# A change to a kernel

A Trainium2 kernel in Tile for eight cores. Each change is traced through the code before it is run; then its result is given, and at the end why.

## The inputs

From the reference program:

~~~python
kernel_name = 'mk_conv_attn_hybrid_d2_conv_nhwc96_b0d37e'
~~~

The reference program's inputs, by name, type and shape, before any split over the cores:

~~~text
x: bfloat16 [4, 64, 64, 96]
L0_conv_ln_gamma: bfloat16 [96]
L0_conv_ln_beta: bfloat16 [96]
L0_conv_W_in: bfloat16 [96, 4896]
L0_conv_b_in: bfloat16 [4896]
L0_conv_W_out: bfloat16 [96, 96]
L0_conv_b_out: bfloat16 [96]
L1_attn_Wqkv: bfloat16 [96, 288]
L1_attn_bqkv: bfloat16 [288]
L1_attn_Wff: bfloat16 [96, 96]
L1_attn_bff: bfloat16 [96]
L1_ffn_W1: bfloat16 [384, 96]
L1_ffn_b1: bfloat16 [384]
L1_ffn_W2: bfloat16 [96, 384]
L1_ffn_b2: bfloat16 [96]
~~~

## The kernel

This version passes the check below.

~~~python
import numpy as np
import ml_dtypes
import concourse.bass as bass
from concourse import mybir
from concourse.libnrt import get_dma_mask_from_physical, logical_to_physical_core_id
from concourse.libnrt import PhysicalAddress
BF = mybir.dt.bfloat16
F32 = mybir.dt.float32
F16 = mybir.dt.float16
U16 = mybir.dt.uint16
AL = mybir.AluOpType
AF = mybir.ActivationFunctionType
ET = mybir.EngineType
LNEXP = "natural_log_exp_and_others"
SIGMOID = "sigmoid_and_others"
NU = 24
PLAN = ((0, 2, 0, 0, 128), (2, 4, 1, 0, 128), (4, 6, 2, 0, 128), (6, 7, 3, 0, 64), (7, 8, 3, 64, 64))
ONE_BF2 = float(np.array([1, 1], ml_dtypes.bfloat16).view(np.float32)[0])
ONE_HF2 = float(np.array([1, 1], np.float16).view(np.float32)[0])
C = 96
H = 48
T = 4096
CH = 512
NCH = T // CH
NG = 4
GRP = 512
MAGIC = float(3 * 2 ** 30)
def input_shard_spec():
    return {"x": (("core_a", "core_b"), None, None, None)}
def _tables():
    bf = np.zeros((128, 128 + 144 + 96 + 96 + 64 + 96 + 64 * 12), np.float32)
    off = {}
    pos = 0
    def put(name, arr):
        nonlocal pos
        off[name] = (pos, arr.shape[0], arr.shape[1])
        bf[: arr.shape[0], pos:pos + arr.shape[1]] = arr
        pos += arr.shape[1]
    put("ident", np.eye(128, dtype=np.float32))
    ind = np.zeros((128, 144), np.float32)
    for cg in range(3):
        for p in range(128):
            ind[p, cg * 48 + cg * 16 + p // 8] = 1.0
    put("ind", ind)
    j = -1.0 / 96.0
    jhi = float(np.float32(j).astype(ml_dtypes.bfloat16))
    put("jhi", np.full((96, 96), jhi, np.float32))
    put("jlo", np.full((96, 96), j - jhi, np.float32))
    oh = np.zeros((96, 64), np.float32)
    for k in range(8):
        oh[:, k * 8 + k] = 1.0
    put("oh", oh)
    hm = np.zeros((96, 96), np.float32)
    for h in range(6):
        hm[h * 16:(h + 1) * 16, h * 16:(h + 1) * 16] = 16.0
    put("hm", hm)
    sel = np.zeros((8, 8 * 96), np.float32)
    for k in range(8):
        sel[k, k * 96:(k + 1) * 96] = 1.0
    put("sel", sel)
    f = np.zeros((96, 288), np.float32)
    f[:, 0:96] = np.eye(96) - 1.0 / 96.0
    for c in range(96):
        g = c // 3
        f[g * 3:(g + 1) * 3, 96 + c] = 1.0 / 3.0
    f[:, 192:288] = np.eye(96)
    return bf.astype(ml_dtypes.bfloat16), off, f
def kernel(tc, ins, outs):
    nc = tc.nc
    out = outs[0]
    x = ins["x"]
    tab, off, ftab = _tables()
    tab_d = nc.inline_tensor(tab, name="tab_bf")
    ftab_d = nc.inline_tensor(ftab, name="tab_f32")
    one_d = (nc.inline_tensor(np.ones((1, T), ml_dtypes.bfloat16), name="one_bf"),
             nc.inline_tensor(np.ones((1, T), np.float16), name="one_hf"))
    W_in, b_in = ins["L0_conv_W_in"], ins["L0_conv_b_in"]
    with (
        tc.sbuf_pool(name="const", bufs=1) as cp,
        tc.sbuf_pool(name="work", bufs=2) as wp,
    ):
        yo = cp.tile([H, NG * GRP], BF, name="yo")
        s1o = cp.tile([C, C], BF, name="s1o")
        gath = [cp.tile([128, 8, 384], BF, name="gath%d" % g) for g in range(NG)]
        with tc.manual_schedule():
            work = body(nc, tc, ins, out, x, tab, off, tab_d, ftab_d, one_d, W_in, b_in,
                        cp, wp, yo, s1o, gath)
            next(work)
            with tc.collective(
                replica_groups=[list(range(8))],
                shared_outs=[yo[:], s1o[:], *[g[:] for g in gath]],
                sems=6 + NG,
            ) as cc:
                try:
                    work.send(cc)
                except StopIteration:
                    pass
def peer(arm, rank):
    logical = arm.logical - arm.logical % 8 + rank
    phys = logical_to_physical_core_id(logical, arm.node_id_4)
    pa = PhysicalAddress.from_phys(phys, node_id=arm.node_id_4)
    return pa, get_dma_mask_from_physical(arm.pa.phys, phys)
def body(nc, tc, ins, out, x, tab, off, tab_d, ftab_d, one_d, W_in, b_in,
         cp, wp, yo, s1o, gath):
    nc.scalar.preload_act_table_set(LNEXP)
    ones = cp.tile([128, 512], BF, name="ones")
    nc.vector.memset(ones[:].bitcast(F32), ONE_BF2)
    tabs = cp.tile([128, tab.shape[1]], BF, name="tabs")
    nc.sync.dma_start(out=tabs[:, 0:128], in_=tab_d[:, 0:128])
    xt = cp.tile([128, 8, 4, C], BF, name="xt")
    xv = x.rearrange("b h w c -> (b h w) c").rearrange("(m p j) c -> p m j c", p=128, j=4)
    for i, eng in enumerate((nc.scalar, nc.sync, nc.scalar, nc.sync)):
        eng.dma_start(out=xt[:, 2 * i:2 * i + 2], in_=xv[:, 2 * i:2 * i + 2])
    nc.scalar.dma_start(out=tabs[:, 128:], in_=tab_d[:, 128:])
    ftabs = cp.tile([C, 288], F32, name="ftabs")
    nc.gpsimd.dma_start(out=ftabs[:], in_=ftab_d[:, :])
    gamb = cp.tile([C, 1], BF, name="gamb")
    nc.gpsimd.dma_start(out=gamb[:], in_=ins["L0_conv_ln_gamma"].rearrange("(n o) -> n o", o=1))
    betab = cp.tile([C, 1], BF, name="betab")
    nc.gpsimd.dma_start(out=betab[:], in_=ins["L0_conv_ln_beta"].rearrange("(n o) -> n o", o=1))
    def K(name):
        o, r, n = off[name]
        return tabs[0:r, o:o + n]
    ident = K("ident")
    i96 = ident[0:C, 0:C]
    hb_sp = nc.sync.partition_id() % 2
    hb_pe = nc.tensor.partition_id() % 2
    NW = 3 * H + 3 * 768
    W = cp.tile([C + 1, NW], BF, name="W")
    Wn = cp.tile([128, NW], F16, name="Wn")
    nc.vector.memset(Wn[C:128, :].bitcast(F32), 0.0)
    b_in2 = b_in.rearrange("(o n) -> o n", o=1)
    big_in = W_in[:, 3 * C:].rearrange("c (k n) -> c k n", k=3)
    big_b = b_in2[:, 3 * C:].rearrange("c (k n) -> c k n", k=3)
    for base, dst in ((2 * C, 0), (0, H)):
        nc.sync.dma_start(out=W[0:C, dst:dst + H], in_=W_in[:, bass.ds(hb_sp * H + base, H)])
        nc.sync.dma_start(out=W[C:C + 1, dst:dst + H], in_=b_in2[:, bass.ds(hb_sp * H + base, H)])
    Wv = W[:, 3 * H:].rearrange("c (k n) -> c k n", k=3)
    nc.sync.dma_start(out=Wv[0:C], in_=big_in[:, :, bass.ds(hb_sp * 768, 768)])
    nc.sync.dma_start(out=Wv[C:C + 1], in_=big_b[:, :, bass.ds(hb_sp * 768, 768)])
    nc.sync.dma_start(out=W[0:C, 2 * H:3 * H], in_=W_in[:, bass.ds(hb_sp * H + C, H)])
    nc.sync.dma_start(out=W[C:C + 1, 2 * H:3 * H], in_=b_in2[:, bass.ds(hb_sp * H + C, H)])
    AO, BO, CO = 3 * H, 3 * H + 768, 3 * H + 1536
    xT = cp.tile([128, T], BF, name="xT")
    xn = cp.tile([128, T], F16, name="xn")
    nc.vector.memset(xT[C:128, :].bitcast(F32), ONE_BF2)
    ua = cp.tile([128, NG * GRP], BF, name="ua")
    w1 = cp.tile([128, 3, C], BF, name="w1")
    nc.gpsimd.dma_start(out=w1[:], in_=ins["L1_ffn_W1"].rearrange("(b p) c -> p b c", p=128))
    w2 = cp.tile([C, 384], BF, name="w2")
    nc.gpsimd.dma_start(out=w2[:], in_=ins["L1_ffn_W2"][:, :])
    b1 = cp.tile([128, 3, 1], BF, name="b1")
    nc.gpsimd.dma_start(out=b1[:], in_=ins["L1_ffn_b1"].rearrange("(b p o) -> p b o", p=128, o=1))
    b2 = cp.tile([128, C], BF, name="b2")
    nc.gpsimd.dma_start(out=b2[:], in_=ins["L1_ffn_b2"].rearrange("(o n) -> o n", o=1).to_broadcast([128, C]))
    Ib = cp.tile([128, C], BF, name="Ib")
    nc.vector.memset(Ib[C:128, :], 0.0)
    nc.gpsimd.dma_start(out=Ib[0:C, :], in_=tab_d[0:C, 0:C])
    nc.gpsimd.dma_start(out=Ib[C:C + 1, :], in_=ins["L0_conv_b_out"].rearrange("(o n) -> o n", o=1))
    Wqkv = cp.tile([128, 288], BF, name="Wqkv")
    nc.vector.memset(Wqkv[C:128, :], 0.0)
    nc.gpsimd.dma_start(out=Wqkv[0:C, :], in_=ins["L1_attn_Wqkv"][:, :])
    nc.gpsimd.dma_start(out=Wqkv[C:C + 1, :], in_=ins["L1_attn_bqkv"].rearrange("(o n) -> o n", o=1))
    Wff = cp.tile([C, C], BF, name="Wff")
    nc.gpsimd.dma_start(out=Wff[:], in_=ins["L1_attn_Wff"][:, :])
    bff = cp.tile([1, C], BF, name="bff")
    nc.gpsimd.dma_start(out=bff[:], in_=ins["L1_attn_bff"].rearrange("(o n) -> o n", o=1))
    nc.gpsimd.memset(xn[C:128, :].bitcast(F32), ONE_HF2)
    nc.gpsimd.memset(ua[C:128, :].bitcast(F32), ONE_BF2)
    for g in gath:
        nc.gpsimd.memset(g[:].rearrange("p a b -> p (a b)").bitcast(F32), 0.0)
    cc = yield
    Wo = cp.tile([H, 2, C], BF, name="Wo")
    nc.sync.dma_start(out=Wo[:, 0, :], in_=ins["L0_conv_W_out"][bass.ds(hb_sp * H, H), :])
    nc.sync.dma_start(out=Wo[:, 1, :], in_=ins["L0_conv_W_out"][bass.ds(H - hb_sp * H, H), :])
    eps = cp.tile([128, 2], F32, name="eps")
    nc.vector.memset(eps[:, 0:1], 1e-5)
    nc.vector.memset(eps[:, 1:2], 1e-3)
    du = cp.tile([C, T + 1], F16, name="du")
    nc.vector.memset(du[:, 0:1], 0.0)
    gd = cp.tile([H, T], F16, name="gd")
    ysb = [cp.tile([H, 2, 4 * p[4]], BF, name="ysb%d" % i) for i, p in enumerate(PLAN)]
    xo = cp.tile([128, NG * GRP], BF, name="xo")
    t_tok = cp.tile([128, NG, 4, C], F32, name="t_tok")
    u_tok = [cp.tile([128, PLAN[i][4] // 32, C + 1], BF, name="u_tok%d" % i) for i in range(len(PLAN))]
    for u in u_tok:
        nc.gpsimd.memset(u[:, :, C:C + 1], 1.0)
    M = cp.tile([128, C], BF, name="M")
    nc.vector.memset(M[C:128, :], 0.0)
    W1T = cp.tile([C, 3, 128], F16, name="W1T")
    W2T = cp.tile([128, 3, C], F16, name="W2T")
    b1f = cp.tile([128, 3], F32, name="b1f")
    b2h = cp.tile([128, C], F16, name="b2h")
    WqT = cp.tile([C, C + 1], BF, name="WqT")
    s1 = cp.tile([C, C], BF, name="s1")
    n1 = cp.tile([C, C], BF, name="n1")
    e97 = cp.tile([1, C + 1], BF, name="e97")
    nc.vector.memset(e97[:], 0.0)
    nc.vector.memset(e97[:, C:C + 1], 1.0)
    def q_mul(ap16):
        u = ap16.bitcast(U16)
        nc.vector.tensor_scalar(u, u, MAGIC, MAGIC, AL.add, AL.subtract)
    def moments(src, name):
        n = src.shape[1]
        bs = wp.tile([128, n, 6], F32, name=name + "b")
        mv = wp.tile([128, n, 2], F32, name=name + "m")
        for q in range(n):
            nc.vector.bn_stats(bs[:, q, :], src[:, q, :])
        for q in range(n):
            nc.vector.bn_aggr(mv[:, q, :], bs[:, q, :])
        return mv
    def rstd(mv, name):
        n = mv.shape[1]
        lv = wp.tile([128, n], F32, name=name + "l")
        nc.scalar.activation(lv[:], mv[:, :, 1], AF.Ln, bias=eps[:, 0:1])
        r = wp.tile([128, n], F32, name=name + "r")
        nc.scalar.activation(r[:], lv[:], AF.Exp, scale=-0.5)
        return r
    def center(dst, src, mv, r):
        for q in range(src.shape[1]):
            nc.vector.tensor_scalar(dst[:, q, :], src[:, q, :], mv[:, q, 0:1], r[:, q:q + 1], AL.subtract, AL.mult)
    idh = cp.tile([128, 128], F16, name="idh")
    nc.gpsimd.tensor_copy(idh[:], ident)
    Gs = cp.tile([C + 1, C + 1], F16, name="Gs")
    Hs = cp.tile([C + 1, C], BF, name="Hs")
    with (
        tc.psum_pool(name="psb", bufs=2) as psb,
        tc.psum_pool(name="psm", bufs=1) as psm,
    ):
        scan_phase(**{k: v for k, v in locals().items()})
    with tc.psum_pool(name="pst", bufs=1) as pst:
        tail_phase(**{k: v for k, v in locals().items() if k not in ("psb", "psm")})
def scan_phase(nc, tc, cc, ins, cp, wp, psb, psm, yo, s1o, xt, K, ident, i96, hb_pe, W, AO, BO, CO,
               gamb, betab, Wn, NW, Wo, Ib, Wqkv, Wff, bff, w1, w2, b1, b2, eps, ones, xT, xn, ua, du, gd, ysb, xo, t_tok, u_tok,
               M, W1T, W2T, b1f, b2h, WqT, s1, n1, e97, q_mul, moments, rstd, center, Gs, Hs, ftabs, hb_sp, **_):
    def big(shape, dt, name):
        return psb.tile(shape, dt, name=name, tag="big")
    def misc(shape, name, dt=F32):
        return psm.tile(shape, dt, name=name, tag="misc", bufs=2)
    def warm(n):
        p = misc([128, CH], "warm")
        for _ in range(n):
            nc.tensor.matmul(p[:], ones[:, 0:128], ones[:], start=True, stop=True)
    fold = cp.tile([C + 1, C + 1], F16, name="fold")
    gamf = cp.tile([C, 1], F32, name="gamf")
    nc.vector.memset(fold[C:C + 1, :], 0.0)
    nc.vector.memset(fold[C:C + 1, C:C + 1], 1.0)
    sv = cp.tile([C, 1], F32, name="sv")
    cen = cp.tile([128, C], F16, name="cen")
    nc.vector.memset(cen[C:128, :], 0.0)
    nc.vector.tensor_copy(cen[0:C, :], ftabs[:, 0:96])
    nc.vector.tensor_copy(gamf[:], gamb[:])
    nc.vector.tensor_scalar(fold[0:C, 0:C], ftabs[:, 0:96], gamf[:], None, AL.mult)
    nc.vector.tensor_copy(fold[0:C, C:C + 1], betab[:])
    warm(7)
    bst = cp.tile([C, 8, 6], F32, name="bst")
    for m in range(8):
        tp = big([C, 4, 128], BF, "tp") if m % 2 else misc([C, 4, 128], "tp", BF)
        for j in range(4):
            nc.tensor.transpose(tp[:, j, :], xt[:, m, j, :], ident)
        nc.vector.bn_stats(bst[:, m, :], tp[:].rearrange("c j p -> c (j p)"))
        nc.scalar.copy(xT[0:C, m * CH:(m + 1) * CH].rearrange("c (p j) -> c j p", j=4), tp[:])
    nc.sync.dma_start(out=xo[:].rearrange("c (k h w) -> c k h w", h=1, w=256),
                      in_=xT[:].rearrange("c (k h w) -> c k h w", h=2, w=256)[:, :, bass.ds(hb_sp, 1), :])
    folded = []
    def fold_mm(i):
        e0, e1 = i * CH, min(NW, (i + 1) * CH)
        q = misc([C + 1, CH], "wfold") if i % 3 < 2 else psm.tile([C + 1, CH], F32, name="wfy", tag="y", bufs=1)
        nc.tensor.matmul(q[:, 0:e1 - e0], fold[:], W[:, e0:e1], start=True, stop=True)
        folded.append((Wn[0:C + 1, e0:e1], q[:, 0:e1 - e0]))
    st = cp.tile([C, 8], F32, name="st")
    gs = psm.tile([C, 2], F32, name="gs", tag="kv", bufs=1)
    fold_mm(0)
    warm(4)
    nc.scalar.copy(*folded[0])
    nc.vector.bn_aggr(st[:, 0:2], bst[:].rearrange("c a b -> c (a b)"))
    nc.vector.scalar_tensor_tensor(st[:, 1:2], st[:, 0:1], st[:, 0:1], st[:, 1:2], AL.mult, AL.add)
    nc.tensor.matmul(gs[:], ftabs[:, 96:192], st[:, 0:2], start=True, stop=True)
    nc.vector.tensor_copy(st[:, 2:4], gs[:])
    nc.vector.scalar_tensor_tensor(st[:, 4:5], st[:, 2:3], st[:, 2:3], st[:, 3:4], AL.mult, AL.subtract)
    nc.scalar.activation(st[:, 5:6], st[:, 4:5], AF.Ln, bias=eps[0:C, 0:1], scale=-1.0)
    nc.scalar.activation(sv[:], st[:, 5:6], AF.Exp, scale=-0.5)
    for i in (1, 2):
        fold_mm(i)
    warm(5)
    nc.vector.tensor_copy(*folded[1])
    for i in range(4):
        sl = slice(2 * i * CH, (2 * i + 2) * CH)
        nc.vector.tensor_scalar(xn[0:C, sl], xT[0:C, sl], st[:, 2:3], sv[:], AL.subtract, AL.mult)
    sel = K("sel").rearrange("p (a b) -> p a b", a=8)
    oh = K("oh").rearrange("p (a b) -> p a b", a=8)
    vs = psm.tile([8, CH], F32, name="vs", tag="kv", bufs=1)
    sqs = []
    def square_sum(i):
        for j in range(2):
            m = 2 * i + j
            nc.tensor.matmul(vs[:], oh[:, m, :], sqs[i][:, j, :], start=(m == 0), stop=(m == 7))
    for i in range(4):
        zp = big([C, 2, CH], F32, "zp")
        for j in range(2):
            m = 2 * i + j
            nc.tensor.matmul(zp[:, j, :], cen[:], xn[:, m * CH:(m + 1) * CH], start=True, stop=True)
        sq = wp.tile([C, 2, CH], BF, name="sq")
        if i == 2:
            zs = wp.tile([C, 2, CH], F16, name="zs", bufs=1)
            nc.vector.tensor_copy(zs[:], zp[:])
            nc.vector.tensor_tensor(sq[:], zs[:], zs[:], AL.mult)
        else:
            nc.scalar.activation(sq[:], zp[:], AF.Square)
        sqs.append(sq)
        if i == 1:
            nc.vector.tensor_copy(*folded[2])
            fold_mm(3)
            warm(1)
        elif i == 2:
            fold_mm(4)
        if i:
            square_sum(i - 1)
    warm(1)
    square_sum(3)
    warm(6)
    lv = wp.tile([8, CH], F32, name="lv", bufs=1)
    nc.scalar.activation(lv[:], vs[:], AF.Ln, bias=eps[0:8, 1:2], scale=1.0 / 96.0)
    rf = wp.tile([8, CH], F16, name="rf", bufs=1)
    nc.scalar.activation(rf[:], lv[:], AF.Exp, scale=-0.5)
    nc.scalar.preload_act_table_set(SIGMOID)
    nc.vector.tensor_copy(*folded[3])
    nc.vector.tensor_copy(*folded[4])
    w1h = cp.tile([128, 3, C], F16, name="w1h")
    w1b = cp.tile([128, 3, C], BF, name="w1b")
    w2h = cp.tile([C, 384], F16, name="w2h")
    w2b = cp.tile([C, 384], BF, name="w2b")
    b1h = cp.tile([128, 3], F16, name="b1h")
    for h_, o_ in ((w1h[:], w1[:]), (w2h[:], w2[:]), (b1h[:], b1[:, :, 0]), (b2h[:], b2[:])):
        nc.vector.tensor_copy(h_, o_)
    for h_ in (w1h, w2h, b1h, b2h):
        q_mul(h_[:])
    nc.vector.tensor_copy(w1b[:], w1h[:])
    nc.vector.tensor_copy(w2b[:], w2h[:])
    nc.vector.tensor_copy(b1f[:], b1h[:])
    def weights(b):
        tp = misc([C, 128], "tw1", BF)
        nc.tensor.transpose(tp[:], w1b[:, b, :], ident)
        tp2 = misc([128, C], "tw2", BF)
        nc.tensor.transpose(tp2[:], w2b[:, b * 128:(b + 1) * 128], i96)
        yield
        nc.scalar.copy(W1T[:, b, :], tp[:])
        nc.scalar.copy(W2T[:, b, :], tp2[:])
    def wq():
        tq = misc([C, C + 1], "tq", BF)
        nc.tensor.transpose(tq[:], Wqkv[0:C + 1, 0:C], ident[0:C + 1, 0:C + 1])
        yield
        nc.scalar.copy(WqT[:], tq[:])
    def scale(m):
        sl = slice(m * CH, (m + 1) * CH)
        rb = misc([C, CH], "rb") if m % 4 not in (2, 3) else psm.tile([C, CH], F32, name="rb", tag=("y", "kv")[m % 4 - 2], bufs=1)
        nc.tensor.matmul(rb[:], sel[:, m, :], rf[:], start=True, stop=True)
        yield
        nc.vector.tensor_tensor(xn[0:C, sl], xn[0:C, sl], rb[:], AL.mult)
    def delta(m):
        sl = slice(m * CH, (m + 1) * CH)
        dup = misc([C, CH], "dup")
        nc.tensor.matmul(dup[:], Wn[:, 0:C], xn[:, sl], start=True, stop=True)
        yield
        nc.scalar.copy(du[:, m * CH + 1:(m + 1) * CH + 1], dup[:])
    def gate(m):
        sl = slice(m * CH, (m + 1) * CH)
        gp = misc([H, CH], "gp")
        nc.tensor.matmul(gp[:], Wn[:, C:C + H], xn[:, sl], start=True, stop=True)
        yield
        gsb[m] = wp.tile([H, CH], F16, name="gsb")
        nc.scalar.activation(gsb[m][:], gp[:], AF.Sigmoid)
    def gate_mul(m):
        yield
        sl = slice(m * CH, (m + 1) * CH)
        nc.vector.tensor_tensor(gd[:, sl], gsb[m][:], du[0:H, m * CH + 1:(m + 1) * CH + 1], AL.mult)
    rows, gsb = {}, {}
    def spread(m):
        yield
        c0 = m * CH
        dbc = wp.tile([128, 3, CH], F16, name="dbc")
        ubc = wp.tile([128, 3, CH], F16, name="ubc")
        for cg in range(3):
            nc.sync.dma_start(out=dbc[:, cg, :],
                              in_=du[cg * 16:(cg + 1) * 16, c0:c0 + CH].rearrange("(a o) t -> a o t", o=1).to_broadcast([16, 8, CH]))
            nc.sync.dma_start(out=ubc[:, cg, :],
                              in_=du[H + cg * 16:H + (cg + 1) * 16, c0 + 1:c0 + 1 + CH].rearrange("(a o) t -> a o t", o=1).to_broadcast([16, 8, CH]))
        rows[m] = dbc, ubc
    ind = K("ind").rearrange("p (a b) -> p a b", a=3)
    a_s, b_s, c_s, ap_, bp_, g_, cg_, yp_ = ({} for _ in range(8))
    groups = ((AO, "pa", a_s, 3), (BO, "pb", b_s, 3), (CO, "pc", c_s, 4))
    def proj(k, which):
        m, cg = divmod(k, 3)
        c0 = m * CH
        for base, name, dst, bufs in groups[which]:
            p = big([128, 2, CH], F32, name)
            for sh in range(2):
                o = base + cg * 256 + sh
                nc.tensor.matmul(p[:, sh, :], Wn[:, o:o + 255:2], xn[:, c0:c0 + CH], start=True, stop=True)
            dst[k] = wp.tile([128, 2, CH], F16, name=name + "s", bufs=bufs)
            nc.scalar.copy(dst[k][:], p[:])
    def mul_a(k):
        m, cg = divmod(k, 3)
        ap_[k] = wp.tile([128, 2, CH], F16, name="ap_")
        nc.vector.tensor_tensor(ap_[k][:], a_s.pop(k)[:], rows[m][0][:, cg:cg + 1, :].to_broadcast([128, 2, CH]), AL.mult)
    def mul_b(k, eng=nc.gpsimd):
        m, cg = divmod(k, 3)
        bp_[k] = wp.tile([128, 2, CH], F16, name="bp_", bufs=3)
        eng.tensor_tensor(bp_[k][:], b_s.pop(k)[:], rows[m][1][:, cg:cg + 1, :].to_broadcast([128, 2, CH]), AL.mult)
    def scan(k, sh):
        if sh == 0:
            g_[k] = wp.tile([128, 2, CH], BF, name="g%d" % (k % 3))
        init = 0.0 if k < 3 else g_[k - 3][:, sh, CH - 1:CH]
        nc.vector.tensor_tensor_scan(g_[k][:, sh, :], ap_[k][:, sh, :], bp_[k][:, sh, :], init, AL.mult, AL.add)
    def mul_c(k, sh=None):
        if sh is not None:
            if sh == 0:
                cg_[k] = wp.tile([128, 2, CH], BF, name="cgp", bufs=4)
            nc.vector.tensor_tensor(cg_[k][:, sh, :], c_s[k][:, sh, :], g_[k][:, sh, :], AL.mult)
            return
        cg_[k] = wp.tile([128, 2, CH], BF, name="cgp", bufs=4)
        eng = nc.vector if k % 3 == 0 or k >= NU - 2 else nc.gpsimd
        eng.tensor_tensor(cg_[k][:], c_s.pop(k)[:], g_[k][:], AL.mult)
    def total(k):
        m, cg = divmod(k, 3)
        if cg == 0:
            yp_[m] = psm.tile([H, CH], F32, name="yp", tag="y", bufs=1)
        for sh in range(2):
            nc.tensor.matmul(yp_[m][:], ind[:, cg, :], cg_[k][:, sh, :],
                             start=(cg == 0 and sh == 0), stop=(cg == 2 and sh == 1))
    def finish(m):
        c0 = m * CH
        i = next(i for i, p in enumerate(PLAN) if p[0] <= m < p[1])
        o = (m - PLAN[i][0]) * 256
        nc.vector.tensor_tensor(ysb[i][:, :, o:o + 256],
                                yp_[m][:].rearrange("c (h w) -> c h w", h=2),
                                gd[:, c0:c0 + CH].rearrange("c (h w) -> c h w", h=2), AL.mult)
    def send(i):
        yield
        k0, k1 = PLAN[i][0:2]
        for arm in tc.SwitchCoreId([ET.Pool], n=128):
            r = arm.logical % 8
            pa, mask = peer(arm, r ^ 1)
            cc.remote_dma(yo[:, k0 * 256:k1 * 256], ysb[i][:, 1 - r % 2, :], remote_sem=cc.sems[i],
                          pid=pa.pnc, routing_id=pa.rid, dma_engine_mask=mask)
    def arrive(i):
        yield
        k0, k1 = PLAN[i][0:2]
        cc.wait_inc(cc.sems[i], 16, acquire=[yo[:, k0 * 256:k1 * 256]])
    gram = [None]
    parts = {}
    def post_sum(i):
        k0, k1, grp, p0, rows = PLAN[i]
        n = rows // 32
        tp = parts[i, "tp"] = misc([128, n, C], "tps")
        for q in range(n):
            c0, c1 = k0 * 256 + q, k1 * 256
            nc.tensor.matmul(tp[:, q, :], xo[:, c0:c1:n], Ib[:], start=True, stop=False)
            nc.tensor.matmul(tp[:, q, :], ysb[i][:, bass.ds(hb_pe, 1), q::n], Wo[:, 0, :], start=False, stop=False)
            nc.tensor.matmul(tp[:, q, :], yo[:, c0:c1:n], Wo[:, 1, :], start=False, stop=True)
        yield
        parts[i, "mv"] = moments(tp, "pu%d" % n)
        if n == 4:
            nc.scalar.copy(t_tok[:, grp], tp[:])
        else:
            th = wp.tile([128, n, C], F32, name="th")
            nc.scalar.copy(th[:], tp[:])
            nc.sync.dma_start(out=t_tok[p0:p0 + rows, grp].rearrange("p (e q) c -> p e (q c)", e=2),
                              in_=th[:].rearrange("p q c -> p (q c)"))
    def post_rstd(i):
        yield
        parts[i, "r"] = rstd(parts[i, "mv"], "pu%d" % (PLAN[i][4] // 32))
    def post_norm(i):
        yield
        center(u_tok[i][:, :, 0:C], parts[i, "tp"], parts[i, "mv"], parts[i, "r"])
    def post_bias(i):
        yield
        mv, r = parts[i, "mv"], parts[i, "r"]
        parts[i, "b"] = b = wp.tile([128, 4], F32, name="nmr")
        nc.vector.scalar_tensor_tensor(b[:], mv[:, :, 0], -1.0, r[:], AL.mult, AL.mult)
    def post_scale(i):
        yield
        for q in range(4):
            nc.scalar.activation(u_tok[i][:, q, 0:C], parts[i, "tp"][:, q, :], AF.Identity,
                                 bias=parts[i, "b"][:, q:q + 1], scale=parts[i, "r"][:, q:q + 1])
    def post_gram(i):
        if gram[0] is None:
            gram[0] = psm.tile([C + 1, C + 1], F32, name="gram", tag="kv", bufs=1)
        n = PLAN[i][4] // 32
        for q in range(n):
            nc.tensor.matmul(gram[0][:], u_tok[i][:, q, :], u_tok[i][:, q, :],
                             start=(i == 0 and q == 0), stop=(i == len(PLAN) - 1 and q == n - 1))
        yield
    def post_turn(i):
        grp, p0, n = PLAN[i][2:]
        ut = misc([C, n // 32, 128], "ut", BF)
        for q in range(n // 32):
            nc.tensor.transpose(ut[:, q, :], u_tok[i][:, q, 0:C], ident)
        yield
        dst = ua[0:C, grp * GRP:(grp + 1) * GRP].rearrange("c (q p) -> c q p", q=4)
        if n == 128:
            nc.scalar.copy(dst, ut[:])
        else:
            for e in range(2):
                nc.scalar.copy(dst[:, 2 * e:2 * e + 2, p0:p0 + n], ut[:, :, e::2])
    jobs = {}
    def at(slot, fn, *args):
        jobs.setdefault(slot, []).append((fn, args))
    def table():
        yield
        nc.scalar.preload_act_table_set(LNEXP)
    for m in range(2, 8):
        at(2 * m - 3, delta, m)
        at(3 * m - 3, spread, m)
    for m, slot in enumerate((2, 4, 6, 8, 10, 11, 12, 12)):
        at(slot, gate, m)
        at(slot + 1, gate_mul, m)
    at(13, table)
    for b in range(3):
        at(20 + b // 2, weights, b)
    at(21, wq)
    late = (send, arrive, post_sum, post_rstd, post_norm, post_gram, post_turn)
    early = (send, arrive, post_sum, post_rstd, post_bias, post_scale, post_gram, post_turn)
    for i, slots in enumerate(((10, 11, 12, 13, 14, 15, 16, 17), (14, 15, 16, 17, 18, 19, 20, 21),
                               (20, 21, 22, 23, 23, 24, 25), (22, 22, 23, 24, 24, 25), (23, 24, 25, 26, 27, 28))):
        for s, fn in zip(slots, early if i < 2 else late):
            at(s, fn, i)
    def run(fn, *args):
        for _ in fn(*args):
            pass
    heads = [scale(m) for m in range(8)]
    for m in (0, 1):
        next(heads[m])
    next(heads[0], None)
    run(delta, 0)
    for m in (2, 3):
        next(heads[m])
    for m in (1, 2, 3):
        next(heads[m], None)
    run(spread, 0)
    proj(0, slice(0, 2))
    next(heads[4])
    next(heads[4], None)
    run(delta, 1)
    run(spread, 1)
    proj(0, slice(2, 3))
    proj(1, slice(0, 2))
    for m in (6, 7, 5):
        next(heads[m])
    proj(1, slice(2, 3))
    mul_a(0)
    mul_b(0, nc.vector)
    last = max(jobs)
    sums = {}
    for j in range(NU - 2):
        sums.setdefault(min(j + 3, max(j + 2, NU - 2)), []).append(j)
    NEED = {"weights": 2}
    NEED.update(dict.fromkeys(("gate_mul", "post_bias", "post_scale", "spread", "send", "arrive", "post_rstd", "post_norm", "post_gram", "table"), 0))
    for k in range(last + 1):
        if k + 2 < NU:
            proj(k + 2, slice(0, 1))
        for j in sums.get(k, ()):
            total(j)
        now = []
        for fn, args in jobs.get(k, ()):
            need = NEED.get(fn.__name__, 1)
            while now and sum(n for _, n in now) + need > 2:
                next(now.pop(0)[0], None)
            job = fn(*args)
            next(job, None)
            now.append((job, need))
        if k + 2 < NU:
            proj(k + 2, slice(1, 3))
        if k < NU:
            scan(k, 0)
        if k < 2:
            for m in ((6, 7), (5,))[k]:
                next(heads[m], None)
        if k + 1 < NU:
            mul_b(k + 1, nc.vector if k == 0 else nc.gpsimd)
            mul_a(k + 1)
        if k == NU - 1:
            mul_c(k - 1)
            total(k - 1)
            mul_c(k, 0)
        if k < NU:
            scan(k, 1)
        if 0 <= k - 1 < NU - 2:
            mul_c(k - 1)
        for j in sums.get(k, ()):
            if j % 3 == 2:
                finish(j // 3)
        if k == NU - 1:
            mul_c(k, 1)
            total(k)
            finish(7)
        for job, _ in now:
            next(job, None)
    nc.scalar.mul(Gs[:], gram[0][:], 1.0 / 64.0)
    hp = misc([C + 1, C], "hp")
    nc.tensor.matmul(hp[:], Gs[:], Wqkv[0:C + 1, C:2 * C], start=True, stop=True)
    nc.scalar.copy(Hs[:], hp[:])
    sp = misc([C, C], "sp")
    nc.tensor.matmul(sp[:], Wqkv[0:C + 1, 2 * C:3 * C], Hs[:], start=True, stop=True)
    nc.vector.tensor_tensor(s1[:], sp[:], K("hm"), AL.mult)
    for arm in tc.SwitchCoreId([ET.Pool], n=128):
        pa, mask = peer(arm, (arm.logical % 8) ^ 1)
        cc.remote_dma(s1o[:], s1[:], remote_sem=cc.sems[5], pid=pa.pnc, routing_id=pa.rid, dma_engine_mask=mask)
    for i in (3, 4):
        run(post_turn, i)
    cc.wait_inc(cc.sems[5], 16, acquire=[s1o[:]])
    n1p = misc([C, C], "n1p")
    nc.tensor.matmul(n1p[:], s1[:], Wff[:], start=True, stop=False)
    nc.tensor.matmul(n1p[:], s1o[:], Wff[:], start=False, stop=True)
    nc.vector.tensor_copy(n1[:], n1p[:])
    mp = misc([C + 1, C], "mp")
    nc.tensor.matmul(mp[:], WqT[:], n1[:], start=True, stop=False)
    nc.tensor.matmul(mp[:], e97[:], bff[:], start=False, stop=True)
    nc.vector.tensor_copy(M[0:C + 1, :], mp[:])
def tail_phase(nc, tc, cc, out, cp, wp, pst, gath, t_tok, ua, M, W1T, W2T, b1f, b2h, idh,
               q_mul, moments, rstd, center, **_):
    ov = out.rearrange("b h w c -> b (h w c)").rearrange("b (k h q e) -> b k h q e", k=8, h=2, q=64)
    def group(grp):
        hold = {}
        def attend():
            t2p = pst.tile([128, 4, C], F32, name="t2p", bufs=2)
            for q in range(4):
                o = grp * GRP + q * 128
                nc.tensor.matmul(t2p[:, q, :], ua[:, o:o + 128], M[:], start=True, stop=True)
            t2 = hold["t2"] = wp.tile([128, 4, C], F32, name="t2", bufs=4)
            nc.vector.tensor_tensor(t2[:], t2p[:], t_tok[:, grp], AL.add)
            hold["mv"] = moments(t2, "fu")
        def normal():
            r = rstd(hold["mv"], "fu")
            xk = hold["xk"] = wp.tile([128, 4, C], F16, name="xk")
            center(xk, hold["t2"], hold["mv"], r)
            q_mul(xk[:])
        def turn():
            xp = pst.tile([C, 4, 128], F16, name="xp")
            for q in range(4):
                nc.tensor.transpose(xp[:, q, :], hold["xk"][:, q, :], idh[:])
            hold["xq"] = wp.tile([C, GRP], F16, name="xq")
            nc.scalar.copy(hold["xq"][:].rearrange("c (q p) -> c q p", q=4), xp[:])
        def hidden():
            h1 = wp.tile([128, 3, GRP], F16, name="h1", tag="ubc")
            h2 = hold["h2"] = wp.tile([128, 3, GRP], F16, name="h2", tag="dbc")
            for b in range(3):
                hp = pst.tile([128, GRP], F32, name="hp", bufs=3)
                nc.tensor.matmul(hp[:], W1T[:, b, :], hold["xq"][:], start=True, stop=True)
                nc.scalar.copy(h1[:, b, :], hp[:])
                if b > 0:
                    nc.vector.tensor_scalar(h2[:, b, :], h1[:, b, :], b1f[:, b:b + 1], 0.0, AL.add, AL.max)
            nc.scalar.activation(h2[:, 0, :], h1[:, 0, :], AF.Relu, bias=b1f[:, 0:1])
            q_mul(h2[:])
        def final():
            h2 = hold["h2"]
            yq = pst.tile([128, 4, C], F32, name="yq", bufs=2)
            for q in range(4):
                for b in range(3):
                    nc.tensor.matmul(yq[:, q, :], h2[:, b, q * 128:(q + 1) * 128], W2T[:, b, :],
                                     start=(b == 0), stop=(b == 2))
            y1 = wp.tile([128, 4, C], F16, name="y1")
            nc.scalar.copy(y1[:], yq[:])
            y2 = wp.tile([128, 4, C], F16, name="y2")
            nc.vector.tensor_tensor(y2[:], y1[:], b2h[:, None, :].to_broadcast([128, 4, C]), AL.add)
            fin = gath[grp][:, 0, :]
            nc.vector.tensor_tensor(fin.rearrange("p (a b) -> p a b", a=4), hold["t2"][:], y2[:], AL.add)
        return attend, normal, turn, hidden, final
    def ship(grp):
        sem = cc.sems[6 + grp]
        for arm in tc.SwitchCoreId([ET.Pool], n=128):
            r = arm.logical % 8
            if r == 0:
                cnt = 0
                for s in range(1, 8):
                    ps = logical_to_physical_core_id(arm.logical + s, arm.node_id_4)
                    cnt += bin(get_dma_mask_from_physical(ps, arm.pa.phys)).count("1")
                cc.wait_inc(sem, cnt, acquire=[gath[grp][:]])
            else:
                pa, mask = peer(arm, 0)
                cc.remote_dma(gath[grp][:, r, :], gath[grp][:, 0, :], remote_sem=sem,
                              pid=pa.pnc, routing_id=pa.rid, dma_engine_mask=mask)
        for kk in range(2):
            for h in range(2):
                nc.sync.dma_start(out=ov[:, 2 * grp + kk, h].rearrange("b q e -> q b e"),
                                  in_=gath[grp][kk * 64:(kk + 1) * 64, h:8:2, :])
    stages = [group(grp) for grp in range(NG)]
    for step in range(NG + 4):
        for lag in (3, 4, 2, 1, 0):
            grp = step - lag
            if 0 <= grp < NG:
                stages[grp][lag]()
        if step >= 4:
            ship(step - 4)
~~~

## The check

Each version is built for the chip and then run in the instruction-level simulator with its race detector on. The run must end, and the outputs must be finite and agree with the reference within bounds. A version can fail by a data race, a semaphore race, a deadlock, NaN or inf, wrong values, a read of memory that it has not written, or a refusal by the build. The simulator fills memory that was never written with NaN and refuses most reads of bytes that still belong to an earlier tile. Tile gives a tile its slot at its first write; tiles of one tag take their slots in the order in which the code first writes them, while other ready work may be reordered; a deadlock over slots is found when the kernel is built. The race detector takes semaphore waits and drains, with what follows from them, as order. Queue order serves between TensorE's matmuls and transposes, except in the row-tile case below; on another engine it does not order a compute instruction's write after an earlier compute instruction's read, whatever the distance. It also counts as data races, when nothing orders them, two engines on one PSUM bank and 32-partition quadrant, reads included; two matmuls from different row tiles of one tiling mode into one bank and quadrant; and two Pool instructions in which different Q7 cores both read or both write the same 16 partitions, the cores being counted from each operand's start partition. A wait on an engine's compute instruction covers its earlier compute instructions. Most reads of SBUF or PSUM bytes last written under another tensor's name are refused, padding included.

## Change 1, to the kernel above

~~~diff
--- before.py
+++ after.py
@@ -300,9 +300,9 @@
         for j in range(2):
             m = 2 * i + j
             nc.tensor.matmul(zp[:, j, :], cen[:], xn[:, m * CH:(m + 1) * CH], start=True, stop=True)
-        sq = wp.tile([C, 2, CH], BF, name="sq")
+        sq = wp.tile([C, 2, CH], BF, name="sq", tag="ap_")
         if i == 2:
-            zs = wp.tile([C, 2, CH], F16, name="zs", bufs=1)
+            zs = wp.tile([C, 2, CH], F16, name="zs", tag="bp_", bufs=3)
             nc.vector.tensor_copy(zs[:], zp[:])
             nc.vector.tensor_tensor(sq[:], zs[:], zs[:], AL.mult)
         else:
@@ -388,7 +388,7 @@
         rows[m] = dbc, ubc
     ind = K("ind").rearrange("p (a b) -> p a b", a=3)
     a_s, b_s, c_s, ap_, bp_, g_, cg_, yp_ = ({} for _ in range(8))
-    groups = ((AO, "pa", a_s, 3), (BO, "pb", b_s, 3), (CO, "pc", c_s, 4))
+    groups = ((AO, "pa", a_s, 4), (BO, "pb", b_s, 4), (CO, "pc", c_s, 6))
     def proj(k, which):
         m, cg = divmod(k, 3)
         c0 = m * CH
@@ -415,10 +415,10 @@
     def mul_c(k, sh=None):
         if sh is not None:
             if sh == 0:
-                cg_[k] = wp.tile([128, 2, CH], BF, name="cgp", bufs=4)
+                cg_[k] = wp.tile([128, 2, CH], BF, name="cgp", bufs=5)
             nc.vector.tensor_tensor(cg_[k][:, sh, :], c_s[k][:, sh, :], g_[k][:, sh, :], AL.mult)
             return
-        cg_[k] = wp.tile([128, 2, CH], BF, name="cgp", bufs=4)
+        cg_[k] = wp.tile([128, 2, CH], BF, name="cgp", bufs=5)
         eng = nc.vector if k % 3 == 0 or k >= NU - 2 else nc.gpsimd
         eng.tensor_tensor(cg_[k][:], c_s.pop(k)[:], g_[k][:], AL.mult)
     def total(k):
@@ -517,11 +517,11 @@
         at(slot + 1, gate_mul, m)
     at(13, table)
     for b in range(3):
-        at(20 + b // 2, weights, b)
-    at(21, wq)
+        at((16, 16, 21)[b], weights, b)
+    at(16, wq)
     late = (send, arrive, post_sum, post_rstd, post_norm, post_gram, post_turn)
     early = (send, arrive, post_sum, post_rstd, post_bias, post_scale, post_gram, post_turn)
-    for i, slots in enumerate(((10, 11, 12, 13, 14, 15, 16, 17), (14, 15, 16, 17, 18, 19, 20, 21),
+    for i, slots in enumerate(((10, 11, 12, 13, 14, 15, 16, 17), (15, 16, 17, 18, 19, 20, 21, 22),
                                (20, 21, 22, 23, 23, 24, 25), (22, 22, 23, 24, 24, 25), (23, 24, 25, 26, 27, 28))):
         for s, fn in zip(slots, early if i < 2 else late):
             at(s, fn, i)
@@ -548,17 +548,18 @@
     for m in (6, 7, 5):
         next(heads[m])
     proj(1, slice(2, 3))
+    proj(2, slice(0, 3))
     mul_a(0)
     mul_b(0, nc.vector)
     last = max(jobs)
     sums = {}
     for j in range(NU - 2):
-        sums.setdefault(min(j + 3, max(j + 2, NU - 2)), []).append(j)
+        sums.setdefault(min(j + (4 if j < 13 else 3), max(j + 2, NU - 2)), []).append(j)
     NEED = {"weights": 2}
     NEED.update(dict.fromkeys(("gate_mul", "post_bias", "post_scale", "spread", "send", "arrive", "post_rstd", "post_norm", "post_gram", "table"), 0))
     for k in range(last + 1):
-        if k + 2 < NU:
-            proj(k + 2, slice(0, 1))
+        if k + 3 < NU:
+            proj(k + 3, slice(0, 1))
         for j in sums.get(k, ()):
             total(j)
         now = []
@@ -569,8 +570,8 @@
             job = fn(*args)
             next(job, None)
             now.append((job, need))
-        if k + 2 < NU:
-            proj(k + 2, slice(1, 3))
+        if k + 3 < NU:
+            proj(k + 3, slice(1, 3))
         if k < NU:
             scan(k, 0)
         if k < 2:
@@ -627,19 +628,19 @@
             for q in range(4):
                 o = grp * GRP + q * 128
                 nc.tensor.matmul(t2p[:, q, :], ua[:, o:o + 128], M[:], start=True, stop=True)
-            t2 = hold["t2"] = wp.tile([128, 4, C], F32, name="t2", bufs=4)
+            t2 = hold["t2"] = wp.tile([128, 4, C], F32, name="t2", tag="pcs", bufs=6)
             nc.vector.tensor_tensor(t2[:], t2p[:], t_tok[:, grp], AL.add)
             hold["mv"] = moments(t2, "fu")
         def normal():
             r = rstd(hold["mv"], "fu")
-            xk = hold["xk"] = wp.tile([128, 4, C], F16, name="xk")
+            xk = hold["xk"] = wp.tile([128, 4, C], F16, name="xk", tag="g0")
             center(xk, hold["t2"], hold["mv"], r)
             q_mul(xk[:])
         def turn():
             xp = pst.tile([C, 4, 128], F16, name="xp")
             for q in range(4):
                 nc.tensor.transpose(xp[:, q, :], hold["xk"][:, q, :], idh[:])
-            hold["xq"] = wp.tile([C, GRP], F16, name="xq")
+            hold["xq"] = wp.tile([C, GRP], F16, name="xq", tag="gsb")
             nc.scalar.copy(hold["xq"][:].rearrange("c (q p) -> c q p", q=4), xp[:])
         def hidden():
             h1 = wp.tile([128, 3, GRP], F16, name="h1", tag="ubc")
@@ -659,9 +660,9 @@
                 for b in range(3):
                     nc.tensor.matmul(yq[:, q, :], h2[:, b, q * 128:(q + 1) * 128], W2T[:, b, :],
                                      start=(b == 0), stop=(b == 2))
-            y1 = wp.tile([128, 4, C], F16, name="y1")
+            y1 = wp.tile([128, 4, C], F16, name="y1", tag="g1")
             nc.scalar.copy(y1[:], yq[:])
-            y2 = wp.tile([128, 4, C], F16, name="y2")
+            y2 = wp.tile([128, 4, C], F16, name="y2", tag="g2")
             nc.vector.tensor_tensor(y2[:], y1[:], b2h[:, None, :].to_broadcast([128, 4, C]), AL.add)
             fin = gath[grp][:, 0, :]
             nc.vector.tensor_tensor(fin.rearrange("p (a b) -> p a b", a=4), hold["t2"][:], y2[:], AL.add)
~~~

### Trace

1. Hunks in order.
 - `sq` moves to tag `ap_`, and `zs` to tag `bp_` with bufs=3.
 - `groups` bufs go 3/3/4 to 4/4/6 for `pas`, `pbs`, `pcs`.
 - `cgp` bufs go 4 to 5 at both sites.
 - `weights` moves from slots 20, 20, 21 to 16, 16, 21, and `wq` from 21 to 16 (PSUM `misc`, 2 slots).
 - PLAN[1]'s jobs move from 14..21 to 15..22.
 - `proj(2, slice(0, 3))` is added before `mul_a(0)`, and the loop projects k+3.
 - `total(j)` is at j+4 for j<13.
 - In the tail, `t2` goes to `pcs`, `xk` to `g0`, `xq` to `gsb`, `y1` to `g1`, `y2` to `g2`.

2. Space. Growth is 2048+2048+4096+2048 = 10240 bytes per partition. Removed tags are `sq` 4096, `zs` 2048, `t2` 6144, `xk` 1536, `xq` 2048, `y1` 1536 and `y2` 1536, or 18944. New tenants fit their slots: `t2` is 1536 in 2048, `xk`, `y1`, `y2` are 768 in 2048, `xq` is 1024 in 1024, `sq` and `zs` are 2048 in 2048. SBUF use shrinks, and no PSUM shape changes.

3. `sq` in `ap_`. Can a stale tenant be read or a slot never be freed? Four `sq` tiles use two slots. `sq`(2) is written at i=2, after `square_sum(0)` at i=1; `sq`(3) at i=3 follows `square_sum(1)` at i=2. `square_sum(3)` precedes `mul_a(0)` in the code. `mul_a` writes all of `[128, 2, CH]`, so the 96-partition tenant leaves no unwritten rows behind. `zs` is one tile read only by the multiply after it; `bp_` then has three slots and `mul_b` writes whole tiles. Every reader precedes the next tenant's first write, so nothing circular arises here.

4. Look-ahead of three: are the sources ready? `proj(2)` has m=0, and `next(heads[0], None)` finished that scale. At k=0, `proj(3)` has m=1, finished by `for m in (1, 2, 3): next(heads[m], None)`. At k=3 m=2 and at k=6 m=3, both from that same line. At k=9 `proj(12)` has m=4, finished before the loop. At k=12 `proj(15)` has m=5, finished at k=1; m=6 and 7 were finished at k=0. At k=20 `proj(23)` is the last. Each `xn` chunk is normalised in program order before its projection.

5. Slots for the projections. At iteration k, `a_s[k+3]` is written while k+1 and k+2 are unread, since `mul_a(k+1)` comes later in that iteration. That makes three live of four; the predecessor k-1 was read at k-2. `pbs` counts the same. For `pcs`, `c_s[k-1]` is read by `mul_c(k-1)` late in iteration k, so k-1..k+3 are live: five of six. Trips: k=0 writes the fourth `pas` without a wait; k=1 writes `a_s[4]` over `a_s[0]`, read by `mul_a(0)` before the loop; k=3 writes `c_s[6]` over `c_s[0]`, read at k=1; k=20 writes `c_s[23]` over `c_s[17]`, read at k=18. No slot wait looks forward. `big` has two slots, each freed by the ACT copy right after its matmuls.

6. Sums. The formula gives 0→4, 11→15, 12→16, 13→16, 14→17, 18→21, 19→22, 20→22, 21→23. Is accumulation order broken where 12 and 13 meet? `setdefault(...).append(j)` keeps 12 before 13; 12 has cg=0, opens `yp_[4]` with start=True, and 13 has cg=1. `yp_[3]` closes with j=11 at k=15 and `finish(3)` reads it in that iteration, before `total(12)` at 16 takes the single `y` slot. Earlier ends: `finish(0)` at 6, `finish(1)` at 9, `finish(2)` at 12. `cg_[12]` and `cg_[13]` are produced at 13 and 14. The order survives.

7. `cgp` with five slots: at iteration k, `total(k-4)` has run and `mul_c(k-1)` adds a tile, so k-3..k-1 are live, three in all. The last iterations hold no more: at 23 `total(21)`, then `mul_c(22)`, `total(22)`, then `mul_c(23)` by halves.

8. Does `send(1)` precede its data? `ysb[1]` holds m=2 and 3, so it needs `finish(3)` at 15. Slot 15 holds `spread(6)`, `post_scale(0)`, `send(1)`, all of need 0, so no early pop happens. The body after `yield` runs in the final `for job, _ in now`, after `finish`. `send(0)` at 10 follows `finish(1)` at 9. `arrive(1)` completes at the end of 16, and `post_sum(1)` issues its `yo` reads at 17. Remote bytes are therefore waited for first, with the same per-plan semaphore and count 16.

9. `misc`, two slots, with `tps` held over iterations. `tps`(0) is held 12 to the end of 15 (`post_scale(0)`), `tps`(1) 17 to the end of 20, `tps`(2) 22 to 23, `tps`(3) 23 to 24.
 Slot 16 has `weights(0)`, `weights(1)`, `wq`, `post_gram(0)`, `arrive(1)`. `weights(0)` takes both; 2+2>2 pops it, running its copies; `weights(1)` takes both; 2+1>2 pops it; `wq` takes one. No `tps` is live at 16, so both slots can be had.
 Slot 17 has `post_turn(0)` and `post_sum(1)`, one each. Slots 18 to 20 allocate none. Slot 21 has `weights(2)` with both slots free, plus `post_gram(1)` and `arrive(2)`. Slot 22 has `post_turn(1)` and `post_sum(2)`, one each, and at 23 `post_sum(3)` takes the slot that `ut` gave back. A cycle was the plausible danger in this hunk; the hold windows leave 16 and 21 empty.

10. Sources of the moved work: `w1b` and `w2b` are cast before `weights` is even defined, and `Wqkv` is loaded at the start. `WqT`, `W1T`, `W2T` are read only after the loop. `gram[0]` opens at 16 with i=0, then i=1 at 21, i=2 at 24, so start and stop stay first and last. `post_gram(1)` at 21 follows `post_scale(1)` at 20, and `post_turn(1)` at 22 also follows it; `ua` is read in the tail.

11. Tail tags. Four `t2` tiles may be live at once between `attend` and `final`; `pcs` has six slots and its scan tenants end with `mul_c(23)`. `xk` lives from lag 1 to lag 2 in two `g0` slots, `xq` from lag 2 to lag 3 in two `gsb` slots, and `y1`, `y2` die inside `final`. In a step, lag 3 runs before lag 2 and lag 2 before lag 1, so readers are issued before the next writers. The earlier `g0` readers, `scan(21)` and `mul_c(21)`, are already issued. Each new tenant is written whole over the shape that is read: `center` covers all four q, the copies and adds cover full tiles. Reuse of DVE-read bytes by a DVE write, as in `xk` over `g0`, goes through the slot release with its semaphores, so it does not lean on queue order.

12. Operand legality: no operation changes engine, dtype or memory space. GpSimd still reads only SBUF tiles (`bp_`, `cgp` inputs), in keeping with the Trainium skill's PSUM page, by which GpSimd cannot touch PSUM. Partition starts are unchanged.

13. Weighing. No fault was found. The riskiest new access is `weights(1)` plus `wq` at slot 16 against two `misc` slots, closed by `while now and sum(n for _, n in now) + need > 2` together with `tps`(0) ending at 15 and `tps`(1) starting at 17. Next is `send(1)` at 15, closed by its leading `yield`. Any residual fault would most likely be a slot deadlock. The forecast is a pass.

Verdict before the run: it passes the check (chance of passing: 90 in 100).

### Result

The version passed the check.

## Why change 1 passed

A near version deadlocked:

~~~text
concourse.bass_interp.DeadlockException: Deadlock detected!
Tile tw2_1475 (needed by I-1476, InstMatmult from kernel.py::345) is waiting for a slot of tag 'misc' of pool 'psm' (bufs=2); all of that tag's slots are held by tps_1348, tw1_1473.
If the tiles on a line above must be live at the same time, raise bufs= for their tag or give some of them another tag.
Core 0, ins I-1478, InstMatmult from kernel.py::399 deadlocked waiting for instruction I-1476, InstMatmult from kernel.py::345 to start in instruction I-1478
Core 0, ins I-1479, InstMatmult from kernel.py::399 deadlocked waiting for instruction I-1478, InstMatmult from kernel.py::399 to start in instruction I-1479
[cut]
~~~

From that version to this one:

~~~diff
--- before.py
+++ after.py
@@ -518,6 +518,6 @@
     at(13, table)
     for b in range(3):
-        at(20 + b // 2, weights, b)
-    at(21, wq)
+        at((16, 16, 21)[b], weights, b)
+    at(16, wq)
     late = (send, arrive, post_sum, post_rstd, post_norm, post_gram, post_turn)
     early = (send, arrive, post_sum, post_rstd, post_bias, post_scale, post_gram, post_turn)
~~~

The tightest place is tag `misc`, which has two slots. The deciding rule comes from the code and the message: a tile keeps its slot until its last use, and a job's part after `yield` runs late unless the job is popped.

With PLAN[1] at 15..22, `post_sum(1)` takes a `tps` slot at 17, and `post_scale(1)` reads it only at the end of slot 20. The near version put `weights` at slot 20 (`at(20 + b // 2, weights, b)`). `weights` takes two `misc` tiles before its own `yield`.

The message says `tw2_1475` waits while the slots are held by `tps_1348, tw1_1473`. `tps_1348` is `post_sum(1)`'s tile, the only `tps` live at slot 20. The TensorE transpose I-1476 then cannot start, and I-1478 and I-1479, the matmuls of `proj(23)` that follow `weights(1)` in the code, queue behind it. The `post_scale(1)` reads that would free `tps` come behind ACT work needing those matmuls. `tw1`'s copy stands after the `yield` of `weights(1)`, so it comes behind the same ACT work; `weights(0)` got through because its copies were popped at once.

`at((16, 16, 21)[b], weights, b)` puts the jobs where no `tps` lives: `tps` of job 0 ends at 15 and that of job 1 ends at 20. `wq` at 16 fits after the pop. In the original kernel `post_scale(1)` sat at 19, so slot 20 was free.

On a chip. No chip run of this version is shown, and a pass in the simulator leaves that open.

The trace in hindsight. Step 9 decided it: the windows 12 to 15 and 17 to 20 for `tps`, with "the hold windows leave 16 and 21 empty", are exactly what the near version violated. It did not try the old slot 20, nor follow `tps`(4), taken at 25 and read by `post_norm` at 27. Byte sums 10240 and 18944, the totals 12→16 and 13→16, and the five live `pcs` tiles recount correctly. The pass settles the slot doubt of step 13 and the `send(1)` order of step 8 for this simulator.

To carry over. When a job is shifted to a later slot in a hand-made schedule, list which PSUM tiles stay held across each slot, and check that a job taking all slots of that tag, unless its copies are popped at once, falls only where none is held.
